# A change to a kernel

A Trainium2 kernel in raw Bass. Each change is traced through the code before it is run; then its result is given, and at the end why.

## The inputs

From the reference program:

~~~python
kernel_name = 'mk_conv_preact_d2_conv_nchw512_1294a0'
~~~

The reference program's inputs, by name, type and shape:

~~~text
x: float32 [2, 512, 64, 64]
L0_conv_ln_w: float32 [512]
L0_conv_ln_b: float32 [512]
L0_conv_in_proj_w: float32 [2048, 512]
L0_conv_conv_w: float32 [1024, 4]
L0_conv_conv_b: float32 [1024]
L0_conv_x_proj_w: float32 [64, 1024]
L0_conv_dt_proj_w: float32 [1024, 32]
L0_conv_dt_proj_b: float32 [1024]
L0_conv_A_log: float32 [1024, 16]
L0_conv_D_skip: float32 [1024]
L0_conv_out_proj_w: float32 [512, 1024]
L1_conv_m: float32 [1024, 512]
~~~

## The kernel

This version passes the check below. Parts that the changes do not touch are left out, as marked.

~~~python
from contextlib import ExitStack
import concourse.bass as bass
from concourse import mybir
F32 = mybir.dt.float32
F32R = mybir.dt.float32r
U32 = mybir.dt.uint32
ALU = mybir.AluOpType
ACT = mybir.ActivationFunctionType
AXX = mybir.AxisListType.X
P = 128
NB = 2
L = 64 * 64
T = 512
NJ = L // T
NG = NB * NJ
# ... lines 16 to 18 left out
KD = DI // P
NS = 16
RANK = 32
TAPS = 4
HIST = TAPS - 1
# ... lines 24 to 30 left out
DELTA, DU, U, Z = range(4)
# ... lines 32 to 40 left out
def split_matmul(nc, out, lhs, rhs, start, stop):
    nc.tensor.matmul(out, lhs[0], rhs[0], start=start, stop=False)
    nc.tensor.matmul(out, lhs[1], rhs[0], start=False, stop=False)
    return nc.tensor.matmul(out, lhs[0], rhs[1], start=False, stop=stop)
def group_params(nc, tag, keep, stats, scale, shift, early=()):
    n = NB * KC
# ... lines 47 to 91 left out
def setup(nc, keep, d):
    with ExitStack() as ctx:
# ... lines 94 to 114 left out
        def _(sp):
            sp.dma_start(wf[:], d.w_in).then_inc(weights, 16)
            with sp.Fori(0, NB * KC // 4) as i:
# ... lines 118 to 121 left out
        def _(pool):
# ... lines 123 to 125 left out
            for row in (0, 64):
                pool.dma_start(keep.w_dt[row:row + RANK, :], d.w_dt).then_inc(consts, 16)
                pool.dma_start(keep.w_dt[row + RANK:row + RANK + 1, :], d.b_dt).then_inc(consts, 16)
        @block.scalar
        def _(act):
# ... lines 131 to 134 left out
            for k in range(KC):
                nc.scalar.activation(keep.w_in[0][:, k, :], wf[:, k, :], ACT.Copy, scale=lnw[:, k:k + 1]).then_inc(high, 1)
# ... lines 137 to 139 left out
        def _(pe):
            pe.wait_ge(norm_w, 32)
            pe.wait_ge(weights, 16)
            for m in range(2 * KD):
                for k in range(KC):
                    last = nc.tensor.matmul(bias_ps[:, m:m + 1], wf[:, k, m * P:(m + 1) * P], lnb[:, k:k + 1],
                                            start=(k == 0), stop=(k == KC - 1))
            last.then_inc(bias_done, 1)
        @block.vector
        def _(dve):
# ... lines 150 to 153 left out
            for k in range(KC):
                dve.wait_ge(high, k + 1)
                nc.vector.scalar_tensor_tensor(keep.w_in[1][:, k, :], wf[:, k, :], lnw[:, k:k + 1],
                                               keep.w_in[0][:, k, :].bitcast(F32), ALU.mult, ALU.subtract).then_inc(rest, 1)
            with dve.Fori(0, NB * KC // 4) as i:
                for s in range(4):
                    dve.wait_ge(x_tile[s], 16 * i + 16)
                    for j in range(NJ):
                        last = nc.vector.bn_stats(keep.stats[:, 4 * i + s, j, :], xt[:, s, j * T:(j + 1) * T])
                    last.then_inc(stats_done, 1)
            dve.wait_ge(bias_done, 1)
            nc.vector.tensor_copy(keep.b_in[:], bias_ps[:, 0:2 * KD]).then_inc(rest, 1)
            dve.wait_ge(exp_done, 1)
            nc.vector.tensor_scalar(keep.neg_a[:], alog[:], -1.0, None, ALU.mult).then_inc(rest, 1)
            dve.wait_ge(rest, KC + 2)
# ... lines 169 to 174 stand in the diff
        sd = w.sb("sd", [P, T])
        rs = w.sb("rs", [P, T])
        xn = [w.sb("xn_hi", [P, KC, T], F32R), w.sb("xn_lo", [P, KC, T], F32R)]
        xr = w.sb("xr", [P, 4, HIST + T])
        hist = w.sb("hist", [P, KD, HIST])
        u = w.sb("u", [P, KD, T])
        z = w.sb("z", [P, 4, T])
        delta = w.sb("delta", [P, KD, T])
        du = w.sb("du", [P, KD, T])
# ... lines 184 to 189 left out
        mm = w.ps("mm", [P, RING, T])
# ... lines 191 to 206 left out
        s_mm = w.sem("block_projected")
        s_xr = w.sem("xr_done")
# ... lines 209 to 212 left out
        s_u = w.sem("u_done")
        s_z = w.sem("z_done")
# ... lines 215 to 217 left out
        s_ab = w.sem("abs_done")
        s_rl = w.sem("relu_done")
# ... lines 220 to 225 left out
        s_du = w.sem("du_done")
        s_zero = w.sem("hist_zeroed")
        st_u = [w.sem(f"u_stored{i}") for i in range(2)]
        st_z = [w.sem(f"z_stored{i}") for i in range(2)]
        st_dl = [w.sem(f"delta_stored{i}") for i in range(2)]
        st_du = [w.sem(f"du_stored{i}") for i in range(2)]
# ... lines 232 to 238 stand in the diff
                with eng.Fori(0, NJ - peeled) as j:
                    main(b, j, lambda n: (b, j + n))
                for j in range(NJ - peeled, NJ):
                    main(b, j, lambda n: divmod(b * NJ + j + n, NJ) if b * NJ + j + n < NG else None)
        @block.sync
        def _(sp):
            def load(b, j, g):
                sp.wait_ge(s_xl, KC * g)
                sp.dma_start(v[:], x_view[b, j]).then_inc(s_x, 16)
            def store(g, tile, what, h, done):
                sp.dma_start(d.spill[g][:, 4 * h:4 * h + 4, what, :], tile[:, 4 * h:4 * h + 4, :]).then_inc(done[h], 16)
            def store_z(g, q):
# ... lines 251 to 281 stand in the diff
                sp.wait_ge(s, 32 * NG + 16)
            sp.wait_ge(st_bc, 32 * NG + 32)
        @block.gpsimd
        def _(pool):
            def main(b, j, after):
                g = b * NJ + j
                for m in range(KD):
                    n = KD * g + m
                    pool.wait_ge(s_r, 2 * g + m // 4 + 1)
                    pool.wait_ge(s_ln, 2 * g + m // 4 + 1)
                    nc.gpsimd.tensor_tensor(du[:, m, :], du[:, m, :], r[:, m % 4, :], ALU.subtract).then_inc(s_c1, 1)
                    pool.wait_ge(s_c1, n + 5)
                    nc.gpsimd.tensor_tensor(du[:, m, :], du[:, m, :], e[:, m, :], ALU.add).then_inc(s_c2, 1)
                    pool.wait_ge(s_rl, n + 1 + KD)
                    pool.wait_ge(s_c2, n + 1 + KD)
                    nc.gpsimd.tensor_tensor(delta[:, m, :], delta[:, m, :], du[:, m, :], ALU.add).then_inc(s_dl, 1)
                    pool.wait_ge(s_dl, n + 1)
                    nc.gpsimd.tensor_tensor(du[:, m, :], u[:, m, :], delta[:, m, :], ALU.mult).then_inc(s_du, 1)
            pool.sem_inc(s_c1, 4)
            pool.sem_inc(s_c2, KD)
            pool.sem_inc(s_du, KD)
            chunks(pool, lambda: None, main)
        @block.scalar
        def _(act):
            def norm_v(b, g):
                act.wait_ge(s_x, 16 * g + 16)
                for k in range(KC):
                    c = b * KC + k
                    last = nc.scalar.activation(v[:, k, :], v[:, k, :], ACT.Identity,
                                                bias=keep.shift[:, c:c + 1], scale=keep.scale[:, c:c + 1])
                last.then_inc(s_v, 1)
            def square(g):
                act.wait_ge(s_vc, g + 1)
                act.wait_ge(s_var, g + 1)
                nc.scalar.activation(sq[:], v[:], ACT.Square).then_inc(s_sq, 1)
            def root(g):
                act.wait_ge(s_var, g + 2)
                act.wait_ge(s_rs, g + 1)
# ... lines 320 to 328 stand in the diff
                act.wait_ge(s_cv, n + 5)
                act.wait_ge(s_du, n + 1)
                if m % 4 == 0:
# ... lines 332 to 347 stand in the diff
                nc.scalar.activation(e[:, rows, :], e[:, rows, :], ACT.Exp, scale=-1.0).then_inc(s_e, 1)
                act.wait_ge(s_e, 2 * g + h + 1)
                act.wait_ge(st_du[h], 16 * g + 16)
                nc.scalar.activation(du[:, rows, :], e[:, rows, :], ACT.Ln, bias=1.0).then_inc(s_ln, 1)
            def prologue():
                norm_v(0, 0)
# ... lines 354 to 365 stand in the diff
                    if m == 4 and after(1):
                        square(g + 1)
                    if m == 5 and after(1):
                        root(g + 1)
                silu_u(g, KD - 1)
# ... lines 371 to 381 stand in the diff
            act.sem_inc(s_z, 4)
            act.sem_inc(s_dt, 1)
            act.sem_inc(s_ab, KD)
            chunks(act, prologue, main)
        @block.tensor
        def _(pe):
            def mean(g):
                pe.wait_ge(s_pre, 2 * g + 1)
                pe.wait_ge(s_rs, g + 1)
                nc.tensor.matmul(st_ps[:], keep.mean_w[:], half[:, 0, :], start=True, stop=True).then_inc(s_mu, 1)
# ... lines 392 to 428 stand in the diff
                        var(g + 1)
                pe.wait_ge(s_dt, g + 1)
                for m in range(KD):
# ... lines 432 to 448 stand in the diff
        def _(dve):
            nc.vector.memset(ones[:], 0.0).then_inc(s_zero, 1)
            nc.vector.memset(hist[:], 0.0).then_inc(s_zero, 1)
            dve.wait_ge(s_zero, 2)
            for row in (RANK, 64 + RANK):
                nc.vector.memset(ones[row:row + 1, :], 1.0).then_inc(s_one, 1)
            dve.sem_inc(s_rs, 1)
            dve.sem_inc(s_rl, KD)
# ... lines 457 to 464 left out
            def add_values(g):
                dve.wait_ge(s_v, g + 1)
                dve.wait_ge(s_var, g + 1)
                add_blocks(v, 2 * g)
            def add_squares(g):
                dve.wait_ge(s_sq, g + 1)
                add_blocks(sq, 2 * g + 1)
            def centre(g):
                dve.wait_ge(s_mu, g + 1)
                nc.vector.tensor_tensor(v[:], v[:], over_blocks(st_ps), ALU.subtract).then_inc(s_vc, 1)
            def invert(g):
                dve.wait_ge(s_sd, g + 1)
                nc.vector.reciprocal(rs[:], sd[:]).then_inc(s_rs, 1)
            def normalise(g):
                dve.wait_ge(s_rs, g + 2)
                nc.vector.tensor_tensor(v[:], v[:], over_blocks(rs), ALU.mult).then_inc(s_xn, 1)
# ... lines 481 to 487 stand in the diff
                    dve.wait_ge(s_xh, KC * g + k + 1)
                    nc.vector.tensor_tensor(xn[1][:, k, :], v[:, k, :], xn[0][:, k, :].bitcast(F32),
                                            ALU.subtract).then_inc(s_xl, 1)
            def conv(g, m):
                n = KD * g + m
                slot = m % 4
                dve.wait_ge(s_cv, n + 1)
                dve.wait_ge(s_out, n + 1)
                nc.vector.tensor_copy(xr[:, slot, 0:HIST], hist[:, m, :]).then_inc(s_in, 1)
                dve.wait_ge(s_xr, n + 1)
                dve.wait_ge(s_in, n + 1)
                dve.wait_ge(s_u, n + 1)
                nc.vector.tensor_scalar(acc[:, m % 2, :], xr[:, slot, 0:T], keep.conv_w[:, m, 0:1],
                                        keep.conv_b[:, m:m + 1], ALU.mult, ALU.add).then_inc(s_cs, 1)
                nc.vector.tensor_copy(hist[:, m, :], xr[:, slot, T:T + HIST]).then_inc(s_out, 1)
                for i in range(1, TAPS):
                    dve.wait_ge(s_cs, 3 * n + i)
                    last = nc.vector.scalar_tensor_tensor(acc[:, m % 2, :], xr[:, slot, i:i + T], keep.conv_w[:, m, i:i + 1],
# ... lines 506 to 516 stand in the diff
                nc.vector.tensor_scalar(r[:], e[:, 4 * h:4 * h + 4, :], 1.0, -1.0, ALU.add, ALU.add).then_inc(s_r, 1)
            def prologue():
                add_values(0)
                centre(0)
                add_squares(0)
# ... lines 522 to 553 stand in the diff
    NT = KD * NS
    NP = NT // 2
    NC = NT // 4
    PI = NS // 2
    XR = 8
    POOLED = (0, 2, 4)
# ... lines 560 to 563 left out
    for p, r in enumerate(PAST):
# ... lines 565 to 570 left out
    with ExitStack() as ctx:
# ... lines 572 to 606 left out
        def chunks(eng, body, before=None):
            for b in range(NB):
                if before:
                    before(b)
                body(b, 0, 0, [(b - 1, NJ - 1), (b - 1, NJ - 2)] if b else [], True)
                body(b, 1, 1, [(b, 0), (b - 1, NJ - 1)] if b else [(b, 0)], True)
                with eng.Fori(1, NJ // 2 - (b == NB - 1)) as jj:
                    for u in range(2):
                        j = 2 * jj + u
                        body(b, j, u, [(b, j - 1), (b, j - 2)], True)
                if b == NB - 1:
                    body(b, NJ - 2, 0, [(b, NJ - 3), (b, NJ - 4)], True)
                    body(b, NJ - 1, 1, [(b, NJ - 2), (b, NJ - 3)], False)
        @block.sync
        def _(sp):
# ... lines 622 to 643 left out
            def body(b, j, u, past, more):
                g = b * NJ + j
                for i in range(KD):
                    if i == 0 and past:
                        c_next(g - 1, 3)
                    if i == 1 and past:
                        if len(past) > 1:
                            x1_out(g - 2, 3)
                        x_in(*past[0], 1)
                    if i in (3, 5) and past:
                        x1_out(g - 1, (i - 3) // 2)
                        x_in(*past[0], (i + 1) // 2)
                    if i == 7:
                        if past:
# ... lines 658 to 662 left out
                    elif more:
# ... lines 664 to 683 left out
            chunks(sp, body)
            x1_out(NG - 2, 3)
            x_in(NB - 1, NJ - 1, 1)
            x1_out(NG - 1, 0)
            x_in(NB - 1, NJ - 1, 2)
            x1_out(NG - 1, 1)
            x_in(NB - 1, NJ - 1, 3)
            x1_out(NG - 1, 2)
            x1_out(NG - 1, 3)
            for s in st_x1:
                sp.wait_ge(s, 32 * NG + 16)
        @block.gpsimd
        def _(pool):
            def decay_input(g, k):
# ... lines 698 to 703 left out
                du = blk[:, i % 4, DU:DU + 1, :].broadcast_to([P, 4, T])
                nc.gpsimd.tensor_tensor(dbu[:, k % 2], b_all[:, 4 * q:4 * q + 4, :], du, ALU.mult).then_inc(s_dbu, 1)
# ... lines 706 to 711 left out
            def body(b, j, u, past, more):
                g = b * NJ + j
                for k in range(NC):
                    if k < NC - 1:
                        decay_input(g, k + 1)
                    elif more:
# ... lines 718 to 722 left out
            chunks(pool, body)
        @block.scalar
        def _(act):
# ... lines 726 to 737 left out
            def body(b, j, u, past, more):
                g = b * NJ + j
                for p in range(NP):
# ... lines 741 to 743 left out
                    elif past:
                        keep_state(g - 1, PAST[p])
                    if not BY_POOL[PAST[p]] and (p >= 3 or past):
# ... lines 747 to 749 left out
                    for r in range(2):
                        c = i * NS + n + r
                        nc.scalar.activation(da[:, SLOT[p], r, :], blk[:, i % 4, DELTA, :], ACT.Exp,
                                             scale=keep.neg_a[:, c:c + 1]).then_inc(s_da, 1)
                    if p % PI == 5 and i in (2, 4, 6) and past:
                        x1_sum(g - 1, i // 2 - 1)
                    if p == 5 and len(past) > 1:
# ... lines 757 to 759 left out
            chunks(act, body)
            for p in range(3):
                keep_state(NG - 1, PAST[p])
            x1_sum(NG - 2, 3)
            for m in range(KC):
                x1_sum(NG - 1, m)
        @block.tensor
        def _(pe):
            def project(g, u, m, first, last):
                for i in range(first, last):
                    if i == 0:
                        pe.wait_ge(s_sum, KC * g + m + 1)
                    done = nc.tensor.matmul(o_ps[:], w_out[:, i, m * P:(m + 1) * P], yg[:, u, i, :],
                                            start=(i == 0), stop=False)
                if last == KD:
                    pe.wait_ge(s_x[m % 2], 32 * g + 16 * (m // 2) + 16)
                    nc.tensor.matmul(o_ps[:], keep.ident[:], x_res[:, m % 2, :], start=False, stop=True).then_inc(s_op, 1)
            def body(b, j, u, past, more):
                g = b * NJ + j
                for i in range(KD):
                    pe.wait_ge(s_blk[i % 4], 32 * g + 16 * (i // 4) + 16)
                    pe.wait_ge(s_yg, KD * g + i + 1)
                    nc.tensor.matmul(y_ps[:], skip[:, i, :], blk[:, i % 4, U, :], start=True, stop=False)
                    for p in range(PI * i, PI * i + PI):
# ... lines 784 to 787 left out
                        for r in range(2):
                            last = nc.tensor.matmul(y_ps[:], keep.ident[:], hc[:, p % XR, r, :],
                                                    start=False, stop=(p % PI == PI - 1 and r == 1))
                        last.then_inc(s_acc, 1)
                    if past:
                        project(g - 1, 1 - u, i // 2, 4 * (i % 2), 4 * (i % 2) + 4)
# ... lines 794 to 796 left out
            chunks(pe, body)
            pe.wait_ge(s_yg, KD * NG + 1)
            for m in range(KC):
                project(NG - 1, 1, m, 0, KD)
        @block.vector
        def _(dve):
# ... lines 803 to 807 left out
            def before(b):
# ... lines 809 to 841 left out
            def body(b, j, u, past, more):
                g = b * NJ + j
                for p in range(NP):
# ... lines 845 to 848 left out
                    i, at = divmod(p, PI)
                    if at == 2:
                        if i:
                            gate(g, u, i - 1)
                        elif past:
                            gate(g - 1, 1 - u, KD - 1)
                    if at == 6 and i in (2, 4, 6) and past:
                        statistics(*past[0], i // 2 - 1)
                    if p == 6 and len(past) > 1:
                        statistics(*past[1], KC - 1)
                weigh(g, NP - 1)
            chunks(dve, body, before)
            gate(NG - 1, 1, KD - 1)
            statistics(NB - 1, NJ - 2, KC - 1)
            for m in range(KC):
                statistics(NB - 1, NJ - 1, m)
            dve.wait_ge(s_res, KC * NG)
def memory_setup(nc, keep, d):
    with ExitStack() as ctx:
# ... lines 868 to 881 left out
        PER = T // P
        @block.scalar
        def _(act):
# ... lines 885 to 891 left out
            for n, (c, f) in enumerate(HALVES):
# ... lines 893 to 895 left out
        def _(pe):
            pe.sem_inc(s_lo, 4)
            pe.wait_ge(s_mn, KK)
            for n, (c, f) in enumerate(HALVES):
                pe.wait_ge(s_lo, n + 1)
                for i in range(PER):
                    last = nc.tensor.transpose(tr[:, n % 4, i * P:(i + 1) * P], mn[:, f * PER + i, c * P:(c + 1) * P],
                                               keep.ident[:])
                last.then_inc(s_tr, 1)
        @block.vector
        def _(dve):
# ... lines 907 to 913 left out
            for n, (c, f) in enumerate(HALVES):
                cols = slice(f * T, (f + 1) * T)
# ... lines 916 to 920 left out
def assign(nc, keep, d):
    SUMS = (0, 2, 4, 6, KK)
    TT = T // P
    with ExitStack() as ctx:
# ... lines 925 to 973 left out
        def chunks(eng, main):
            def pair(b, i, fixed):
                for u in range(2):
                    g = b * NJ + 2 * i + u
                    if fixed:
                        main(g, u, g // 2, lambda n: (g + n) // NJ if g + n < NG else None, g == 0)
                    else:
                        main(g, u, b * (NJ // 2) + i, lambda n: b, False)
            for b in range(NB):
                head = 1 if b == 0 else 0
                for i in range(head):
                    pair(b, i, True)
                with eng.Fori(head, NJ // 2 - 1) as i:
                    pair(b, i, False)
                pair(b, NJ // 2 - 1, True)
        @block.sync
        def _(sp):
            def load(g):
                sp.wait_ge(s_vl, g + 1)
                sp.wait_ge(s_vt, TT * g + TT)
                sp.dma_start(v[:], d.x1[g]).then_inc(s_x, 16)
            def store(g, u):
                sp.wait_ge(s_et, 2 * TT * g + 4 * TT)
                sp.dma_start(d.soft[g], et[:, u]).then_inc(st_e[u], 16)
            def main(g, u, i, after, first):
                if after(1) is not None:
                    load(g + 1)
                if not first:
                    store(g - 1, 1 - u)
            for u in range(2):
                sp.sem_inc(st_e[u], 16)
            chunks(sp, main)
            store(NG - 1, 1)
            for u in range(2):
                sp.wait_ge(st_e[u], 16 * NG // 2 + 16)
        @block.gpsimd
        def _(pool):
            nc.gpsimd.memset(keep.count[:], 0.0).then_inc(s_zc, 1)
            pool.wait_ge(s_zc, 1)
            def main(g, u, i, after, first):
                for s in range(TT):
                    n = TT * g + s
                    pool.wait_ge(s_oh, n + 3)
                    pool.wait_ge(s_ct, n + TT + 1)
                    nc.gpsimd.tensor_tensor(keep.count[:], keep.count[:], oh[:, u, s, :].bitcast(F32),
                                            ALU.add).then_inc(s_ct, 1)
            pool.sem_inc(s_ct, TT + 1)
            chunks(pool, main)
            pool.wait_ge(s_ct, TT * NG + TT + 1)
        @block.scalar
        def _(act):
            def norm_v(b, g):
                act.wait_ge(s_x, 16 * g + 16)
                for k in range(KC):
                    c = b * KC + k
                    last = nc.scalar.activation(v[:, k, :], v[:, k, :], ACT.Identity,
                                                bias=keep.shift[:, c:c + 1], scale=keep.scale[:, c:c + 1])
                last.then_inc(s_v, 1)
            def split(g):
                act.wait_ge(s_v, g + 1)
                act.wait_ge(s_sc, TT * g + 1)
                nc.scalar.activation(vp[0][:], v[:], ACT.Copy).then_inc(s_vh, 1)
# ... lines 1036 to 1042 left out
            def exp(g, s):
                act.wait_ge(s_nb, TT * g + s + 1)
                act.wait_ge(s_ix, TT * g + s + 1)
                act.wait_ge(s_tt, 2 * TT * g + 2 * s + 2 * TT - 2)
                nc.scalar.activation(e[:, s % 2, :], sc_ps[:, s % 2, :], ACT.Exp, bias=nb[:, s:s + 1],
                                     scale=rn[:, s:s + 1], accum_out=es[:, s:s + 1]).then_inc(s_ex, 1)
# ... lines 1049 to 1055 left out
            def main(g, u, i, after, first):
                for s in range(TT):
                    tokens(g, u, s)
                act.wait_ge(s_ss, TT * g + TT + 1)
                act.wait_ge(s_cl, g + 1)
                nc.scalar.activation(nrm[:], ss[:], ACT.Sqrt).then_inc(s_nr, 1)
                for s in range(TT):
                    if s == 0 and not first:
                        turned(g - 1, 1 - u, i, TT - 1)
                    if s == TT - 1 and after(1) is not None:
                        split(g + 1)
                    exp(g, s)
                    if s > 0:
                        turned(g, u, i, s - 1)
                    if s == 1 and after(1) is not None:
                        norm_v(after(1), g + 1)
# ... lines 1072 to 1075 left out
            split(0)
            chunks(act, main)
            turned(NG - 1, 1, 0, TT - 1)
        @block.tensor
        def _(pe):
            def turn_tokens(g, s):
# ... lines 1082 to 1085 left out
                for k in range(KC):
                    last = nc.tensor.transpose(tr_ps[:, s % 2, k * P:(k + 1) * P], v[:, k, s * P:(s + 1) * P],
                                               keep.ident[:])
                last.then_inc(s_vt, 1)
            def turn_exp(g, s, tokens_before=None):
                pe.wait_ge(s_en, TT * g + s + 1)
                for f in range(2):
                    if tokens_before is not None:
                        pe.wait_ge(s_xl, TT * tokens_before + f + 3)
                    pe.wait_ge(s_et, 2 * TT * g + 2 * s + f - 1 + 2 * TT)
                    for i in range(4):
                        k = 4 * f + i
                        last = nc.tensor.transpose(tr_ps[:, f, i * P:(i + 1) * P], e[:, s % 2, k * P:(k + 1) * P],
                                                   keep.ident[:])
                    last.then_inc(s_tt, 1)
            def sums(g, u, k):
# ... lines 1102 to 1104 left out
                for s in range(TT):
                    for part in xt:
                        last = nc.tensor.matmul(sum_ps[:, k % 2, :], oh[:, u, s, k * P:(k + 1) * P], part[:, u, s, :],
                                                start=(s == 0 and part is xt[0]), stop=(s == TT - 1 and part is xt[1]))
                last.then_inc(s_sp, 1)
            def main(g, u, i, after, first):
                pe.wait_ge(s_v, g + 1)
                turn_tokens(g, 0)
                turn_tokens(g, 1)
                pe.wait_ge(s_vh, g + 1)
                pe.wait_ge(s_vl, g + 2)
                for s in range(TT):
                    n = TT * g + s
                    pe.wait_ge(s_ex, n + 1)
                    pe.wait_ge(s_oh, n + 1)
                    for f in range(KM // T):
                        cols = slice(f * T, (f + 1) * T)
                        for k in range(KC):
                            last = split_matmul(nc, sc_ps[:, s % 2, cols], [t[:, k, s * P:(s + 1) * P] for t in vp],
                                                [t[:, k, cols] for t in keep.mt], k == 0, k == KC - 1)
                    last.then_inc(s_sc, 1)
                    if s == 0:
                        turn_tokens(g, 2)
                        turn_tokens(g, 3)
                    for k in range(SUMS[s], SUMS[s + 1]):
                        if not first:
                            sums(g - 1, 1 - u, k)
                    if s > 0:
                        turn_exp(g, s - 1, g if s == 1 else None)
                    elif not first:
                        turn_exp(g - 1, TT - 1, g)
# ... lines 1136 to 1139 left out
            chunks(pe, main)
            for k in range(KK):
                sums(NG - 1, 1, k)
                if k == 0:
                    turn_exp(NG - 1, TT - 1)
        @block.vector
        def _(dve):
# ... lines 1147 to 1152 left out
            def split(g):
                dve.wait_ge(s_vh, g + 1)
                nc.vector.tensor_tensor(vp[1][:], v[:], vp[0][:].bitcast(F32), ALU.subtract).then_inc(s_vl, 1)
# ... lines 1156 to 1192 left out
            def main(g, u, i, after, first):
                for s in range(TT):
                    tokens(g, u, s)
                for s in range(TT):
                    if s:
                        softmax(g, s - 1)
                    nearest(g, u, s)
                    if s == TT - 1 and after(1) is not None:
                        split(g + 1)
                    for k in range(SUMS[s], SUMS[s + 1]):
                        if not first:
                            add(g - 1, k)
                softmax(g, TT - 1)
            split(0)
            chunks(dve, main)
            for k in range(KK):
                add(NG - 1, k)
            dve.wait_ge(s_ad, KK * NG + 2)
def readout(nc, keep, d):
    with ExitStack() as ctx:
# ... lines 1213 to 1235 left out
        def chunks(eng, body):
            with eng.Fori(0, NG // 2) as i:
                for u in range(2):
                    body(2 * i + u, u, i)
        @block.gpsimd
        def _(pool):
# ... lines 1242 to 1246 left out
            chunks(pool, body)
        @block.sync
        def _(sp):
            for u in range(2):
                sp.sem_inc(s_st[u], 16)
            for b in range(NB):
                with sp.Fori(0, NJ // 2) as i:
# ... lines 1254 to 1257 left out
            for u in range(2):
                sp.wait_ge(s_st[u], 16 * NG // 2 + 16)
        @block.scalar
        def _(act):
# ... lines 1262 to 1268 left out
            chunks(act, body)
        @block.tensor
        def _(pe):
            pe.sem_inc(s_o, 2 * KC)
            pe.wait_ge(s_one, 1)
            for k in range(KK):
                last = nc.tensor.matmul(o_ps[:, 0, 0, k:k + 1], keep.count[:, k * P:(k + 1) * P], ones[:],
                                        start=True, stop=True)
            last.then_inc(s_cnt, 1)
            pe.wait_ge(s_nl, KK)
            def body(g, u, i):
                pe.wait_ge(s_eh, g + 1)
                pe.wait_ge(s_el, g + 3)
                for m in range(KC):
                    pe.wait_ge(s_r, KC * g + m + 1)
                    for k in range(KK):
                        last = split_matmul(nc, o_ps[:, u, m, :], [t[:, k, m * P:(m + 1) * P] for t in nm],
                                            [t[:, u, k, :] for t in ep], k == 0, k == KK - 1)
                    last.then_inc(s_o, 1)
            chunks(pe, body)
        @block.vector
        def _(dve):
# ... lines 1291 to 1308 left out
            def split(g, u):
                dve.wait_ge(s_eh, g + 1)
                nc.vector.tensor_tensor(ep[1][:, u], et[:, u], ep[0][:, u].bitcast(F32), ALU.subtract).then_inc(s_el, 1)
# ... lines 1312 to 1316 left out
            split(0, 0)
            with dve.Fori(0, NG // 2 - 1) as i:
                for u in range(2):
                    split(2 * i + u + 1, 1 - u)
                    residual(2 * i + u, u, i)
            split(NG - 1, 1)
            residual(NG - 2, 0, NG // 2 - 1)
            residual(NG - 1, 1, NG // 2 - 1)
class Names:
    pass
def program(nc, d):
    d.spill = nc.dram_tensor("spill", (NG, P, KD, 4, T), F32).ap()
    d.bc = nc.dram_tensor("bc", (NG, 2 * NS, T), F32).ap()
    d.x1 = nc.dram_tensor("x1", (NG, P, KC, T), F32).ap()
    d.soft = nc.dram_tensor("soft", (NG, P, KK, T), F32).ap()
    keep = Names()
    with ExitStack() as all_phases:
        w = Place(nc, all_phases, "keep")
        keep.ident = w.sb("ident", [P, P])
        keep.gavg = w.sb("gavg", [P, P])
        keep.gn_eps = w.sb("gn_eps", [P, 1])
        keep.stats = w.sb("stats", [P, NB * KC, NJ, 6])
        keep.scale = w.sb("scale", [P, NB * KC])
        keep.shift = w.sb("shift", [P, NB * KC])
        with ExitStack() as mamba:
# ... lines 1342 to 1344 left out
            with ExitStack() as first:
                w = Place(nc, first, "l0f")
                keep.w_in = [w.sb("w_in_hi", [P, KC, 2 * DI], F32R), w.sb("w_in_lo", [P, KC, 2 * DI], F32R)]
# ... lines 1348 to 1352 left out
                keep.w_dt = w.sb("w_dt", [P, DI])
# ... lines 1354 to 1360 left out
        with ExitStack() as memory:
# ... lines 1362 to 1364 left out
            keep.count = w.sb("count", [P, KM])
# ... lines 1366 to 1380 left out
def kernel(**inputs):
# ... lines 1382 to 1385 left out
    rows = lambda t: t.reshape(-1, P, *t.shape[1:]).swapaxes(0, 1)
    channel = np.arange(P)
    x_dbl = np.zeros((P, DI), np.float32)
    for row, first, count in ((0, 0, RANK), (64, 0, RANK), (40, RANK, NS), (104, RANK + NS, NS)):
        x_dbl[row:row + count] = a["x_proj_w"][first:first + count]
    arrays = {
        "x": a["x"],
        "m": a["m"],
        "w_in": rows(a["in_proj_w"].T),
        "w_out": rows(a["out_proj_w"].T),
        "w_xp": rows(x_dbl.T),
        "w_dt": a["dt_proj_w"].T,
        "b_dt": a["dt_proj_b"][None, :],
        "ln_w": rows(a["ln_w"]),
        "ln_b": rows(a["ln_b"]),
        "conv_w": rows(a["conv_w"]),
        "conv_b": rows(a["conv_b"]),
        "d_skip": rows(a["D_skip"]),
        "a_log": rows(a["A_log"]).reshape(P, -1),
# ... lines 1405 to 1411 left out
    for name, value in arrays.items():
        value = np.ascontiguousarray(value)
        sent[f"in_{name}"] = value
        d.__dict__[name] = nc.dram_tensor(f"in_{name}", value.shape, mybir.dt.from_np(value.dtype), kind="ExternalInput").ap()
    d.out = nc.dram_tensor("out", (NB, DIM, 64, 64), F32, kind="ExternalOutput").ap()
# ... lines 1417 to 1419 left out
~~~

## The check

Each version is built for the chip and then run in the instruction-level simulator with its race detector on. The run must end, and the outputs must be finite and agree with the reference within bounds. A version can fail by a data race, a semaphore race, a deadlock, NaN or inf, wrong values, a read of memory that it has not written, or a refusal by the build. The simulator fills memory that was never written with NaN and refuses most reads of bytes that still belong to an earlier tile.

## Change 1, to the kernel above

~~~diff
--- before.py
+++ after.py
@@ -169,6 +169,11 @@
             dve.wait_ge(eps_set, 2)
 def front(nc, keep, d):
     RING = 4
+    ORDER = [("x", 0)] + [("d", m) for m in range(4)] + [("z", 0)] + [("d", m) for m in range(4, KD)]
+    ORDER += [(what, m) for m in range(1, KD) for what in "xz"]
+    AT = {what: i for i, what in enumerate(ORDER)}
+    def count(g, kind, m):
+        return len(ORDER) * (g + 1 if kind == "d" else g) + AT[kind, m] + 1
     with ExitStack() as ctx:
         w = Place(nc, ctx, "fr")
         v = keep.v
@@ -232,7 +237,6 @@
         st_bc = w.sem("bc_stored")
         block = ctx.enter_context(nc.Block())
         x_view = d.x.rearrange("b (k p) (j r) w -> b j p k (r w)", p=P, j=NJ)
-        NQ = 3 * KD
         def chunks(eng, prologue, main, peeled=1):
             prologue()
             for b in range(NB):
@@ -251,31 +255,44 @@
                 sp.wait_ge(s_z, KD * g + 2 * q + 2 + 4)
                 i = q % 2
                 sp.dma_start(d.spill[g][:, 2 * q:2 * q + 2, Z, :], z[:, 2 * i:2 * i + 2, :]).then_inc(st_z[i], 16)
-            def prologue():
-                load(0, 1, 1)
-            def main(b, j, after):
-                g = b * NJ + j
-                store_z(g, 0)
-                store_z(g, 1)
-                sp.wait_ge(s_u, KD * g + 4 + 2)
-                store(g, u, U, 0, st_u)
-                store_z(g, 2)
-                store_z(g, 3)
-                sp.wait_ge(s_u, KD * g + KD + 2)
-                store(g, u, U, 1, st_u)
+            def store_bc(g):
                 sp.wait_ge(s_dt, g + 2)
                 sp.dma_start(d.bc[g][0:NS, :], dt[40:40 + NS, :]).then_inc(st_bc, 16)
                 sp.dma_start(d.bc[g][NS:2 * NS, :], dt[104:104 + NS, :]).then_inc(st_bc, 16)
-                if after(2):
-                    load(*after(2), g + 2)
-                for h in range(2):
-                    sp.wait_ge(s_du, KD * g + 4 * h + 4 + KD)
-                    store(g, du, DU, h, st_du)
-                    store(g, delta, DELTA, h, st_dl)
+            def store_delta(g, h):
+                sp.wait_ge(s_du, KD * g + 4 * h + 4 + KD)
+                store(g, du, DU, h, st_du)
+                store(g, delta, DELTA, h, st_dl)
+            def store_u(g, h):
+                sp.wait_ge(s_u, KD * g + 4 * h + 4 + 2)
+                store(g, u, U, h, st_u)
+            def main(b, j, after, first=False):
+                g = b * NJ + j
+                if not first:
+                    store_bc(g - 1)
+                if after(1):
+                    load(*after(1), g + 1)
+                store_z(g, 0)
+                store_z(g, 1)
+                if not first:
+                    store_delta(g - 1, 0)
+                store_u(g, 0)
+                store_z(g, 2)
+                store_z(g, 3)
+                if not first:
+                    store_delta(g - 1, 1)
+                store_u(g, 1)
             for s in st_u + st_z + st_dl + st_du:
                 sp.sem_inc(s, 16)
             sp.sem_inc(st_bc, 32)
-            chunks(sp, prologue, main, 2)
+            main(0, 0, lambda n: (0, n), True)
+            for b in range(NB):
+                with sp.Fori(1 - b, NJ - 1) as j:
+                    main(b, j, lambda n: (b, j + n))
+                main(b, NJ - 1, lambda n: (b + n, 0) if b + n < NB else None)
+            store_bc(NG - 1)
+            store_delta(NG - 1, 0)
+            store_delta(NG - 1, 1)
             for s in st_u + st_dl + st_du:
                 sp.wait_ge(s, 16 * NG + 16)
             for s in st_z:
@@ -320,9 +337,9 @@
                 nc.scalar.activation(sd[:], st_ps[:], ACT.Sqrt, bias=keep.gn_eps[:, 0:1]).then_inc(s_sd, 1)
             def keep_x(g, m):
                 n = KD * g + m
-                act.wait_ge(s_mm, NQ * g + 2 * m + 1)
+                act.wait_ge(s_mm, count(g, "x", m))
                 act.wait_ge(s_cv, n + 1)
-                nc.scalar.activation(xr[:, m % 4, HIST:], mm[:, 2 * m % RING, :], ACT.Identity,
+                nc.scalar.activation(xr[:, m % 4, HIST:], mm[:, AT["x", m] % RING, :], ACT.Identity,
                                      bias=keep.b_in[:, m:m + 1]).then_inc(s_xr, 1)
             def silu_u(g, m):
                 n = KD * g + m
@@ -332,16 +349,16 @@
                     act.wait_ge(st_u[m // 4], 16 * g + 16)
                 nc.scalar.activation(u[:, m, :], acc[:, m % 2, :], ACT.Silu).then_inc(s_u, 1)
             def silu_z(g, m):
-                act.wait_ge(s_mm, NQ * g + 2 * m + 2)
+                act.wait_ge(s_mm, count(g, "z", m))
                 if m % 2 == 0:
                     act.wait_ge(st_z[m // 2 % 2], 32 * g + 16 * (m // 4) + 16)
-                nc.scalar.activation(z[:, m % 4, :], mm[:, (2 * m + 1) % RING, :], ACT.Silu,
+                nc.scalar.activation(z[:, m % 4, :], mm[:, AT["z", m] % RING, :], ACT.Silu,
                                      bias=keep.b_in[:, KD + m:KD + m + 1]).then_inc(s_z, 1)
             def absolute(g, m):
                 n = KD * g + m
-                act.wait_ge(s_mm, NQ * g + 2 * KD + m + 1)
+                act.wait_ge(s_mm, count(g, "d", m))
                 act.wait_ge(s_c2, n + 1)
-                nc.scalar.activation(e[:, m, :], mm[:, m % RING, :], ACT.Abs).then_inc(s_ab, 1)
+                nc.scalar.activation(e[:, m, :], mm[:, AT["d", m] % RING, :], ACT.Abs).then_inc(s_ab, 1)
             def exp_log(g, h):
                 rows = slice(4 * h, 4 * h + 4)
                 act.wait_ge(s_ab, KD * g + KD + 4 * h + 4)
@@ -354,12 +371,12 @@
                 square(0)
                 root(0)
                 keep_x(0, 0)
+                silu_z(0, 0)
             def main(b, j, after):
                 g = b * NJ + j
-                for m in range(KD):
-                    if m:
-                        keep_x(g, m)
-                        silu_u(g, m - 1)
+                for m in range(1, KD):
+                    keep_x(g, m)
+                    silu_u(g, m - 1)
                     silu_z(g, m)
                     if m == 1 and after(1):
                         norm_v(after(1)[0], g + 1)
@@ -371,11 +388,16 @@
                 act.wait_ge(s_xd, g + 1)
                 act.wait_ge(st_bc, 32 * g + 32)
                 nc.scalar.activation(dt[:], xd_ps[:], ACT.Identity, bias=ones[:, 0:1]).then_inc(s_dt, 1)
-                for m in range(KD):
-                    absolute(g, m)
-                exp_log(g, 0)
                 if after(1):
                     keep_x(g + 1, 0)
+                for m in range(4):
+                    absolute(g, m)
+                if after(1):
+                    silu_z(g + 1, 0)
+                for m in range(4, KD):
+                    absolute(g, m)
+                nc.scalar.preload_act_table_set("natural_log_exp_and_others")
+                exp_log(g, 0)
                 exp_log(g, 1)
             act.wait_ge(s_one, 2)
             act.sem_inc(s_u, 2)
@@ -392,37 +414,43 @@
             def var(g):
                 pe.wait_ge(s_pre, 2 * g + 2)
                 nc.tensor.matmul(st_ps[:], keep.mean_w[:], half[:, 0, :], start=True, stop=True).then_inc(s_var, 1)
-            def after_x(g, m):
-                pe.wait_ge(s_xr, KD * g + m + 1)
-            def after_z(g, m):
-                pe.wait_ge(s_z, KD * g + m + 1 + 4)
-            def after_dt(g, m):
-                pe.wait_ge(s_ab, KD * g + KD + m + 1)
-                pe.wait_ge(s_rl, KD * g + KD + m + 1)
-            def project(g, q, col):
+            def bank_free(g, kind, m):
+                past, n = ORDER[AT[kind, m] - RING]
+                chunk = g + (kind == "d") - (AT[kind, m] < RING) - (past == "d")
+                if past == "x":
+                    pe.wait_ge(s_xr, KD * chunk + n + 1)
+                elif past == "z":
+                    pe.wait_ge(s_z, KD * chunk + n + 1 + 4)
+                else:
+                    pe.wait_ge(s_ab, KD * chunk + KD + n + 1)
+                    pe.wait_ge(s_rl, KD * chunk + KD + n + 1)
+            def project(g, kind, m, counts=None):
+                col = (m if kind == "x" else KD + m) * P
+                if counts is None:
+                    bank_free(g, kind, m)
                 for k in range(KC):
-                    if q == 0:
+                    if (kind, m) == ("x", 0):
                         pe.wait_ge(s_xh, KC * g + k + 1)
                         pe.wait_ge(s_xl, KC * g + k + 1)
-                    last = split_matmul(nc, mm[:, q % RING, :], [part[:, k, col:col + P] for part in keep.w_in],
+                    last = split_matmul(nc, mm[:, AT[kind, m] % RING, :], [part[:, k, col:col + P] for part in keep.w_in],
                                         [part[:, k, :] for part in xn], k == 0, k == KC - 1)
-                last.then_inc(s_mm, 1)
+                last.then_inc(s_mm, counts or 1)
+            def project_dt(g, first, last):
+                for m in range(first, last):
+                    bank_free(g, "d", m)
+                    row = 64 * (m % 2)
+                    nc.tensor.matmul(mm[:, AT["d", m] % RING, :], keep.w_dt[row:row + RANK + 1, m * P:(m + 1) * P],
+                                     dt[row:row + RANK + 1, :], start=True, stop=True).then_inc(s_mm, 1)
             def prologue():
                 mean(0)
                 var(0)
+                project(0, "x", 0, 1)
+                project(0, "z", 0, 1 + KD)
             def main(b, j, after):
                 g = b * NJ + j
-                for m in range(KD):
-                    if m < 2:
-                        after_dt(g - 1, 4 + 2 * m)
-                    else:
-                        after_x(g, m - 2)
-                    project(g, 2 * m, m * P)
-                    if m < 2:
-                        after_dt(g - 1, 5 + 2 * m)
-                    else:
-                        after_z(g, m - 2)
-                    project(g, 2 * m + 1, (KD + m) * P)
+                for m in range(1, KD):
+                    project(g, "x", m)
+                    project(g, "z", m)
                     if m == 3 and after(1):
                         mean(g + 1)
                     if m == 5 and after(1):
@@ -432,17 +460,13 @@
                     pe.wait_ge(s_u, KD * g + m + 1 + 2)
                     last = nc.tensor.matmul(xd_ps[:], keep.w_xp[:, m, :], u[:, m, :], start=(m == 0), stop=(m == KD - 1))
                 last.then_inc(s_xd, 1)
+                if after(1):
+                    project(g + 1, "x", 0)
                 pe.wait_ge(s_dt, g + 2)
-                for m in range(KD):
-                    if m >= 4:
-                        after_dt(g, m - 4)
-                    elif m % 2 == 0:
-                        after_x(g, 6 + m // 2)
-                    else:
-                        after_z(g, 6 + m // 2)
-                    row = 64 * (m % 2)
-                    nc.tensor.matmul(mm[:, m % RING, :], keep.w_dt[row:row + RANK + 1, m * P:(m + 1) * P],
-                                     dt[row:row + RANK + 1, :], start=True, stop=True).then_inc(s_mm, 1)
+                project_dt(g, 0, 4)
+                if after(1):
+                    project(g + 1, "z", 0)
+                project_dt(g, 4, KD)
             pe.sem_inc(s_var, 1)
             chunks(pe, prologue, main)
         @block.vector
@@ -481,7 +505,7 @@
             def split(g, before=None):
                 dve.wait_ge(s_xn, g + 1)
                 if before is not None:
-                    dve.wait_ge(s_mm, NQ * before + 2 * KD)
+                    dve.wait_ge(s_mm, count(before, "z", KD - 1))
                 for k in range(KC):
                     nc.vector.tensor_copy(xn[0][:, k, :], v[:, k, :]).then_inc(s_xh, 1)
                 for k in range(KC):
@@ -506,11 +530,11 @@
                                                           acc[:, m % 2, :], ALU.mult, ALU.add)
                     last.then_inc(s_cs if i < TAPS - 1 else s_cv, 1)
             def positive(g, m):
-                dve.wait_ge(s_mm, NQ * g + 2 * KD + m + 1)
+                dve.wait_ge(s_mm, count(g, "d", m))
                 dve.wait_ge(s_ab, KD * g + KD + m + 1)
                 if m % 4 == 0:
                     dve.wait_ge(st_dl[m // 4], 16 * g + 16)
-                nc.vector.tensor_scalar(delta[:, m, :], mm[:, m % RING, :], 0.0, None, ALU.max).then_inc(s_rl, 1)
+                nc.vector.tensor_scalar(delta[:, m, :], mm[:, AT["d", m] % RING, :], 0.0, None, ALU.max).then_inc(s_rl, 1)
             def rounded(g, h):
                 dve.wait_ge(s_e, 2 * g + h + 1)
                 dve.wait_ge(s_c1, KD * g + 4 * h + 4)
@@ -522,32 +546,39 @@
                 invert(0)
                 normalise(0)
                 split(0)
-                conv(0, 0)
+                for m in range(4):
+                    conv(0, m)
             def main(b, j, after):
                 g = b * NJ + j
-                for m in range(1, KD):
-                    conv(g, m)
-                    if m == 2 and after(1):
-                        add_values(g + 1)
-                    if m == 3 and after(1):
-                        centre(g + 1)
-                    if m == 4 and after(1):
-                        add_squares(g + 1)
-                    if m == 5 and after(1):
-                        invert(g + 1)
-                    if m == 6 and after(1):
-                        normalise(g + 1)
                 if after(1):
-                    split(g + 1, g)
-                for m in range(KD):
-                    positive(g, m)
+                    add_values(g + 1)
+                    centre(g + 1)
+                conv(g, 4)
+                if after(1):
+                    add_squares(g + 1)
+                conv(g, 5)
+                if after(1):
+                    invert(g + 1)
+                conv(g, 6)
+                if after(1):
+                    normalise(g + 1)
+                conv(g, 7)
                 if after(1) is None or after(1)[0] != b:
                     dve.wait_ge(s_out, KD * g + KD + KD)
                     nc.vector.memset(hist[:], 0.0).then_inc(s_zero, 1)
                     dve.wait_ge(s_zero, b + 3)
+                if after(1):
+                    split(g + 1, g)
+                for m in range(4):
+                    positive(g, m)
+                if after(1):
+                    conv(g + 1, 0)
+                for m in range(4, KD):
+                    positive(g, m)
                 rounded(g, 0)
                 if after(1):
-                    conv(g + 1, 0)
+                    for m in range(1, 4):
+                        conv(g + 1, m)
                 rounded(g, 1)
             chunks(dve, prologue, main)
 def scan(nc, keep, d):
~~~

### Trace

1. Diff, hunk by hunk.
- `front` gains `ORDER`, `AT`, `count`: positions and thresholds for `mm` banks and `s_mm`.
- `NQ` goes.
- Sync: `store_bc`, `store_delta`, `store_u` are split out, the first two moved a chunk later, and loops are peeled by hand; touches `s_dt`, `s_du`, `s_u`, `st_*`, `s_x`.
- Scalar: `keep_x`, `silu_z`, `absolute` use `count` and `AT`; `silu_z(0, 0)` enters the prologue; the next chunk's `keep_x` and `silu_z` mix with `absolute`; a table preload is added.
- Tensor: `bank_free` replaces the `after_*` helpers; the next chunk's x0 and z0 are projected among the dt matmuls; `then_inc(s_mm, counts or 1)`.
- Vector: `split` and `positive` thresholds; conv 0 to 3 of the next chunk moved earlier; `memset(hist)` moved.

2. The order table. With KD = 8 (the `x4`/`x8` halves and `4 * h` slices fit this), `ORDER` is x0=0, d0..d3=1..4, z0=5, d4..d7=6..9, x1=10, z1=11, up to x7=22, z7=23. Its length is 24. Banks are these mod 4: x0 0, d0 1, d1 2, d2 3, d3 0, z0 1, d4 2, d5 3, d6 0, d7 1, x1 2, z1 3. The dt matmuls of chunk g belong to period g+1, so `count(g, "d", m)` is 24(g+1) + AT + 1.

3. Prologue counts. x0 adds 1, giving 1. z0 adds 1 + KD = 9, giving 10, standing in for the absent d0..d7 of a chunk before the first. `count(0, "x", 0)` is 1, and `count(0, "z", 0)` is 6, which only z0's jump to 10 meets. x1 then gives 11 = `count(0, "x", 1)`. The first period agrees. The increment of 9 on a matmul is unusual: the Trainium skill's overview says compute semaphores increment by 1. Whether the builder objects to 9 is not shown by any printed line, so it stays a minor doubt.

4. Bank waits on a middle trip, say g = 5.
- x0 of chunk 6: past is `ORDER[-4]` = x6, chunk = 6 - 1 = 5, `s_xr` >= 47. Reached by `keep_x(5, 6)`.
- d0 of 5: past z6, chunk 5 + 1 - 1 = 5. Reached.
- d1: x7 of 5; d2: z7 of 5. Reached.
- d3: AT 4, past x0, chunk 5 + 1 = 6, `s_xr` >= 49, which is `keep_x(6, 0)`. Scalar issues it before `absolute(5, 0)`, under `if after(1)`.
- z0 of 6: past d0, chunk 6 - 1 = 5; absolute and positive of d0.
- d7: AT 9, past z0, chunk 6, `s_z` >= 48 + 1 + 4 = 53, which is `silu_z(6, 0)`, again under `if after(1)`.
- x1 of 6: past d4, chunk 6 - 1 = 5, `s_ab` >= 40 + 8 + 5. Reached.
A middle trip closes. Two of these waits, for d3 and d7, name the next chunk, so the chunk with no successor needs its own look.

5. First trip, x1 of chunk 0: past d4 of chunk -1, `s_ab` >= 5. `act.sem_inc(s_ab, KD)` and `dve.sem_inc(s_rl, KD)` start both at 8. Met.

6. Last trip, g = NG - 1 = 15 (NB = 2, NJ = 8). In `chunks(pe, prologue, main)` the peeled call passes a lambda that returns None when `b * NJ + j + n < NG` is false; 16 < 16 is false, so `after(1)` is None. The question is what d3 then waits for.
- `if after(1): project(g + 1, "x", 0)` is skipped.
- `project_dt(15, 0, 4)` runs unconditionally. d0, d1 and d2 wait for z6, x7 and z7 of 15, all reached.
- d3: `past, n = ORDER[0]` = x0; chunk = 15 + 1 - 0 - 0 = 16; `pe.wait_ge(s_xr, 8 * 16 + 0 + 1)` is `s_xr` >= 129.
- `s_xr` is incremented once in `keep_x`: 8 per chunk over 16 chunks, 128 in all. `keep_x(16, 0)` stands behind `if after(1)` and is not issued.
No initial increment of `s_xr` can hide in the unseen lines: `conv` waits `s_xr, n + 1` to order its read after the write, and printed scalar startup adds only to `s_u`, `s_z`, `s_dt`, `s_ab`. The tensor queue stops at d3 of chunk 15.

7. The same on the consumer side. After z7 of chunk 15, `s_mm` is 24 * 16 = 384. Without x0 of chunk 16, d0, d1, d2 bring it to 387. `absolute(15, 0)` waits `count(15, "d", 0)` = 384 + 1 + 1 = 386 and passes late, at d1's completion. `absolute(15, 1)` waits 387 and passes, `absolute(15, 2)` waits 388 and never passes. Even with no bank wait, all eight d matmuls would give 392 while `absolute(15, 7)` waits 394. The missing x0 and z0 increments have no stand-in like the prologue's 9. Vector `positive(15, 2)` waits the same counts, and sync's final `store_bc`, `store_delta` wait `s_du`, which never arrives.

8. Could anything stop the run before chunk 15?
- Sync: chunk 0 loads chunk 1; each later main loads g+1 once `s_xl` >= 4(g+1), met by `split(g)`; `store_bc(g - 1)` ahead of it needs `s_dt` >= g + 1, met by the previous chunk's dt. The Fori ranges 1..6 and 0..6 plus peeled calls cover g = 1..15.
- Vector starts main with `add_values(g + 1)`, fed by `norm_v` at scalar m = 1; `centre` is fed by `mean` at m = 3; scalar there needs conv up to 3, done earlier on vector. No cycle.
- `silu_u(g, 4)` needs `du(g-1, 4)`, hence `rounded(g - 1, 1)`, which follows `conv(g, 3)`; that needs `s_u` >= 8g + 4, which with the offset 2 is `silu_u(g, 1)`. No cycle.
- `dt` is rewritten after `st_bc` 32g + 32, which covers the store of g - 1.
- `z` slot 0 for g+1 waits `st_z[0]` at 32(g+1) + 16, both stores of chunk g.
- `hist` is cleared after `s_out` and waited on before `conv(g + 1, 0)`.
- `mm` banks: each reuse waits for its reader, as in step 4, which respects the skill's rule that two engines may not meet in one bank.

9. Build side: `preload_act_table_set` is a new call whose checks are not printed. It takes no operand in SBUF or PSUM, and `exp_log` uses Exp and Ln, both in the set named, by the Trainium skill's ScalarE page. Nothing points to a refusal.

10. Weighing. The forecast is a hang in `front` on the last chunk: the tensor engine waits for `s_xr` >= 129 while 128 is the most that arrives, and scalar waits for an `s_mm` of 388 that never comes. It is certain on every schedule. The earlier chunks show no race, and the matmul increment of 9 and the preload call are only possible refusals, ranked below.

Verdict before the run: it deadlocks (chance of passing: 3 in 100).

### Result

The version failed with a data race.

~~~text
PsumBankConflict: PSUM bank conflict (core 0): PE WRITE(fr_mm) and the earlier Activation READ(fr_mm) both use PSUM bank 0, partitions 0-31, and nothing orders them: the earlier instruction is Activation instruction #15 and engine PE is only synchronized with Activation instructions through #14.
Prior Instruction I-1270 : ACT Activation wait:S[fr_conv_done]>=1 out=[dt.float32@fr_xr_set+3:[[2060, 128], [1, 512]]] in=[dt.float32@fr_mm_set:[[2048, 128], [1, 512]], dt.float32@l0f_b_in_set:[[16, 128], [1, 1]], 1, 0] func=ActivationFunctionType.Identity  update:S[fr_xr_done]++1
Current Instruction I-2062 :  PE Matmult wait:S[fr_relu_done]>=R[PE_tmp_2058] out=[dt.float32@fr_mm_set:[[2048, 128], [1, 512]]] in=[dt.float32r@fr_xn_hi_set:[[2048, 128], [1, 512]], dt.float32r@l0f_w_in_hi_set+256:[[8192, 128], [1, 128]]] start_tensor_calc=True stop_tensor_calc=False tile_size=(128, 128) tile_position=(0, 0) 
~~~

## Trying a fix

PE's write of bank 0 from `w_in_hi` offset 256 is x2. In chunk 0 `bank_free` maps x2 to d6 of chunk -1: `s_rl` >= 7, already met by the initial KD. The reader actually holding bank 0 is `keep_x(0, 0)`, Activation #15. z2 likewise skips `silu_z(0, 0)` in bank 1. The change's order table set this off; waiting once in the prologue for `s_xr` 1 and `s_z` 5 supplies both edges. Steps 6 and 7 give the same slip at the other end: chunk 15 waits on, and counts, x0 and z0 of chunk 16. There d1's wait already covers x6, and d6's covers d0, so d3 and d7 need no wait; d0 and d4 can each add 2, on completion, to reach 386 and 391.

~~~diff
--- before.py
+++ after.py
@@ -436,10 +436,11 @@
                                         [part[:, k, :] for part in xn], k == 0, k == KC - 1)
                 last.then_inc(s_mm, counts or 1)
-            def project_dt(g, first, last):
+            def project_dt(g, first, last, more):
                 for m in range(first, last):
-                    bank_free(g, "d", m)
+                    if more or m % 4 < 3:
+                        bank_free(g, "d", m)
                     row = 64 * (m % 2)
                     nc.tensor.matmul(mm[:, AT["d", m] % RING, :], keep.w_dt[row:row + RANK + 1, m * P:(m + 1) * P],
-                                     dt[row:row + RANK + 1, :], start=True, stop=True).then_inc(s_mm, 1)
+                                     dt[row:row + RANK + 1, :], start=True, stop=True).then_inc(s_mm, 1 if more or m % 4 else 2)
             def prologue():
                 mean(0)
@@ -447,4 +448,6 @@
                 project(0, "x", 0, 1)
                 project(0, "z", 0, 1 + KD)
+                pe.wait_ge(s_xr, 1)
+                pe.wait_ge(s_z, 1 + 4)
             def main(b, j, after):
                 g = b * NJ + j
@@ -464,8 +467,8 @@
                     project(g + 1, "x", 0)
                 pe.wait_ge(s_dt, g + 2)
-                project_dt(g, 0, 4)
+                project_dt(g, 0, 4, after(1))
                 if after(1):
                     project(g + 1, "z", 0)
-                project_dt(g, 4, KD)
+                project_dt(g, 4, KD, after(1))
             pe.sem_inc(s_var, 1)
             chunks(pe, prologue, main)
~~~

The prologue waits order x2 and z2 behind both first readers, neither of which needs a later matmul. In chunk 15 the counts become 386 to 389 and 391 to 394, as the readers expect, and no wait names chunk 16. The increment of 9 already got through the build, so 2 should. The remaining risk is another ordering fault in the rearranged vector, scalar or sync queues, hidden so far. Chance of passing: 85 in 100.

The patched version gave wrong values.

~~~text
output 0 (2, 512, 64, 64): relative error 1.082e-01 (under 2e-2 is asked for); farthest at (0, 389, 29, 4): -234.6017608642578 for -995.8829956054688
~~~

### A second try, on top of the first

The first fault and the hang it hid are gone: the run ends, without a race, and only values are off. A relative error of 1.082e-01 against 2e-2 names no tile. Recounting `count`, `AT`, the banks, `hist`, `z`, `v`, `dt` and the spilled halves gives every consumer its own chunk's data, in chunk 15 too. What remains is the one line that alters how a value is computed: `preload_act_table_set("natural_log_exp_and_others")`. By the Trainium skill's ScalarE page, results come from the active table set, and a function missing from it gives wrong results without a fault. Preloading may change the fits behind `Exp` and `Ln`, or the set that `Silu` meets; which one is likely but not shown. The reordered queues do not need the line, so it alone is taken out.

~~~diff
--- before.py
+++ after.py
@@ -397,5 +397,4 @@
                 for m in range(4, KD):
                     absolute(g, m)
-                nc.scalar.preload_act_table_set("natural_log_exp_and_others")
                 exp_log(g, 0)
                 exp_log(g, 1)
~~~

Without the preload, table selection goes back to whatever served the passing kernel, while all queue orders, counts and bank waits stay. Removing one call that takes no semaphore adds no race or hang. The weak point is the diagnosis: it rests on exclusion, and a value fault in ordered but stale data, or in a left-out line such as those of `add_blocks`, would survive. Chance of passing: 42 in 100.

The patched version passed the check.

The passing run bears out both tries: with the ring mended, taking out `preload_act_table_set` alone turned wrong values into a pass. Which function went wrong is not shown, and the waits and the chunk 15 counts were not tested singly. The patch cures the fault and gives up the preload. "table selection goes back to whatever served the passing kernel" is unproven, since the order of activations has changed. The patched version was not run on a chip.

## Why change 1 failed

In this ring a bank may be reused only if some wait, directly or through a chain of other waits, puts the read by the bank's previous user before the new write. In chunk 0 the previous user of x2's bank is x0, and the wait on d6 of chunk -1 is met by `act.sem_inc(s_ab, KD)` and `dve.sem_inc(s_rl, KD)`, with no read behind it. In later chunks d6 waits for d3 and d3 for x0's reader. Before the change `after_x(g, m - 2)` and `after_z(g, m - 2)` protected x2 and z2.

The rule, in the message and on the Trainium skill's PSUM page, is that two engines on one bank and quadrant must be ordered. On a chip an overlap raises `PSUM_COLLISION` and corrupts reads.

The second fault was one of values. By the skill's ScalarE page, an activation takes its result from the active table set, and that set is state which no operand or semaphore names. No printed line set it by hand before the change. The runs tie the error to the preload call; they show neither which function went wrong nor how the call changed its values.

The trace in hindsight. Step 5 is true of x1 but stopped too early: "`s_ab` >= 5 ... start both at 8. Met." It tested whether the wait would pass, without asking whose read the seeded count stood for. Going on to x2 and z2, and asking who last used banks 0 and 1, gives x0 and z0. Step 8's "each reuse waits for its reader, as in step 4" carried a middle trip, where the d chain exists, over to the first chunk.

Steps 6 and 7 hold by the code on the hang, except that step 7 has the final `store_bc` wait for `s_du`: it waits for `s_dt` >= 17, which does arrive, and only `store_delta` waits for `s_du`. The hang was not run, because the conflict stops chunk 0 first; step 10 missed that, and its "The earlier chunks show no race" is false. In the patched version d3 and d7 of chunk 15 skip their waits, and d0 and d4 add 2 each. Step 3's doubt about the increment of 9 closes, since the patched version keeps `1 + KD`.

Step 9 asked of the preload only whether the build would refuse it. That was the wrong test: the call was accepted, and the values came out wrong until it was removed. Finding `Exp` and `Ln` in the named set did not settle what the call does to their results, or to the `Silu`, `Sqrt` and other activations around it in the loop.

To carry over. When a ring's reuse wait relies on a chain of earlier slots and its semaphores are seeded for a missing first period, list the real previous user of each bank in that period, if it has one, and find a wait, direct or through a chain, that comes after that user's read; a wait that the seed alone meets orders no read. For a call that sets engine state, ask what values it changes as well as whether it builds.
